# A change to a kernel

A Trainium2 kernel in Tile. Each change is traced through the code before it is run; then its result is given, and at the end why.

## The inputs

The reference program's inputs, by name, type and shape:

~~~text
x: float32 [64, 32, 512]
cond_128: float32 [64, 128]
fside_S_0: float32 [32]
L0_cond_W0: float32 [128, 128]
L0_cond_b0: float32 [128]
L0_cond_W1: float32 [128, 128]
L0_cond_b1: float32 [128]
L0_cond_W2: float32 [128, 8]
L0_cond_b2: float32 [8]
L0_cond_weight: float32 [8, 32, 32, 1]
L0_cond_bias_k: float32 [8, 32]
L0_attn_in_proj_w: float32 [10304, 512]
L0_attn_conv_weight: float32 [6144, 4]
L0_attn_conv_bias: float32 [6144]
L0_attn_dt_bias: float32 [64]
L0_attn_A_log: float32 [64]
L0_attn_D: float32 [64]
L0_attn_norm_weight: float32 [4096]
L0_attn_out_proj_w: float32 [512, 4096]
L0_cond2_weight: float32 [32, 8, 9]
L0_cond2_c_weight: float32 [32, 128]
L0_ffn_weight: float32 [512, 512]
L0_ffn_bias: float32 [512]
L0_ffn_centroids: float32 [64, 512]
L0_ffn_assignments: int32 [512]
~~~

## The kernel

This version passes the check below.

~~~python
from contextlib import ExitStack
import concourse.bass as bass
import concourse.tile as tile
from concourse import mybir
from concourse._compat import with_exitstack
F32 = mybir.dt.float32
F32R = mybir.dt.float32r
BF16 = mybir.dt.bfloat16
AF = mybir.ActivationFunctionType
ALU = mybir.AluOpType
AX = mybir.AxisListType
PSUM = bass.MemoryType.PSUM
DRAM = bass.MemoryType.DRAM
P = 128
NB = 64
L = 32
DM = 512
NG = 8
HPG = 8
NT = 4
TOK = 512
NBG = 4
KC = 4
EPS = 1e-05
THRESHOLD = 0.01
INV_TEMPERATURE = 10.0
@with_exitstack
def mamba_block_kernel(
    ctx: ExitStack,
    tc: tile.TileContext,
    x_in, pack1, pack2, wk, win, wdt, wout, tw, wf, bf, cent, asg, cl_in, out,
):
    nc = tc.nc
    const = ctx.enter_context(tc.tile_pool(name="const", bufs=1))
    dram = ctx.enter_context(tc.tile_pool(name="dram", bufs=1, space=DRAM))
    x1_d = [dram.tile([16, L, DM], F32, tag=f"x1_{t}", name=f"x1_{t}") for t in range(NT)]
    wsp_d = [
        dram.tile([P, 2, KC, P], F32, tag=f"wsp_{n}", name=f"wsp_{n}") for n in range(10 * NG)
    ]
    wos_d = [dram.tile([P, 2, KC, DM], F32, tag=f"wos_{g}", name=f"wos_{g}") for g in range(NG)]
    da_d = [dram.tile([P, 256], F32, tag=f"da_{t}", name=f"da_{t}") for t in range(NT)]
    PACK1 = (("condT", NB), ("w0", P), ("w1", P), ("w2", 8), ("b2", 8), ("b0", 1), ("b1", 1))
    PACK2 = (
        ("ident", P), ("cw", P), ("convw", 192), ("convb", 48), ("dsk", 32), ("nw", 32),
        ("same", L), ("pick", 8), ("bk", L), ("dtb", 1), ("alog", 1), ("fs", 1),
    )
    def packed(ap, fields, name, eng):
        n = sum(f[1] for f in fields)
        t = const.tile([P, n], F32, tag=name, name=name)
        eng.dma_start(out=t, in_=ap)
        r, at = {}, 0
        for k, m in fields:
            r[k] = t[:, at : at + m]
            at += m
        return r
    k1 = packed(pack1, PACK1, "pack1", nc.sync)
    ones = const.tile([P, P], F32, tag="ones", name="ones")
    nc.vector.memset(ones, 1.0)
    warm = const.tile([P, 1], F32, tag="warm", name="warm")
    nc.scalar.activation(warm, ones[:, 0:1], AF.Gelu)
    mhalf = const.tile([P, NBG], F32, tag="mhalf", name="mhalf")
    nc.vector.memset(mhalf, -0.5)
    main = ExitStack()
    sb = main.enter_context(tc.tile_pool(name="sb", bufs=1))
    ps = main.enter_context(tc.tile_pool(name="ps", bufs=1, space=PSUM))
    def bank(name, rows=P, cols=TOK):
        return ps.tile([rows, cols], F32, tag="mm", name=name, bufs=7)
    abd = const.tile([P, NBG, P], F32, tag="abd", name="abd")
    nc.vector.memset(abd, 0.0)
    bbd = const.tile([P, NBG, P], F32, tag="bbd", name="bbd")
    nc.vector.memset(bbd, 0.0)
    wk_s = const.tile([P, L, 8], F32, tag="wk_s", name="wk_s")
    nc.sync.dma_start(out=wk_s, in_=wk)
    acc_of = {}
    def load_acc(T):
        acc = sb.tile([P, NBG, DM], F32, tag="acc", name=f"acc{T}", bufs=2)
        nc.sync.dma_start(
            out=acc,
            in_=x_in[16 * T : 16 * T + 16].rearrange("(g b) s d -> (b s) g d", g=NBG),
        )
        acc_of[T] = acc
    load_acc(0)
    k2 = packed(pack2, PACK2, "pack2", nc.sync)
    ident, same, bk_s = k2["ident"], k2["same"], k2["bk"]
    convw_s = k2["convw"].rearrange("p (c k) -> p c k", k=4)
    convb_s, nw_s = k2["convb"], k2["nw"]
    xw = const.tile([P, NG, 4, 4], F32, tag="xw", name="xw")
    xb = const.tile([P, NG, 4], F32, tag="xb", name="xb")
    xd = const.tile([P, NG, 2], F32, tag="xd", name="xd")
    skip = const.tile([P, NG, 2, L], F32, tag="skip", name="skip")
    dta = const.tile([P, 2], F32, tag="dta", name="dta")
    wdt_s = sb.tile([P, KC, P], F32, tag="raw", name="wdt_s", bufs=4)
    nc.sync.dma_start(out=wdt_s, in_=wdt)
    h1_ps = ps.tile([P, NB], F32, tag="gs", name="h1_ps", bufs=1)
    nc.tensor.matmul(h1_ps, lhsT=k1["w0"], rhs=k1["condT"], start=True, stop=True)
    h1 = const.tile([P, NB], F32, tag="h1", name="h1")
    nc.scalar.activation(h1, h1_ps, AF.Gelu, bias=k1["b0"])
    h2_ps = ps.tile([P, NB], F32, tag="gs", name="h2_ps", bufs=1)
    nc.tensor.matmul(h2_ps, lhsT=k1["w1"], rhs=h1, start=True, stop=True)
    h2 = const.tile([P, NB], F32, tag="h2", name="h2")
    nc.scalar.activation(h2, h2_ps, AF.Gelu, bias=k1["b1"])
    agg_of = {}
    def attend(T):
        h2r = sb.tile([P, 16, L], F32, tag="y", name=f"h2r{T}", bufs=3)
        nc.vector.tensor_copy(
            h2r, h2[:, 16 * T : 16 * T + 16].unsqueeze(2).to_broadcast([P, 16, L])
        )
        lg_ps = bank(f"lg_ps{T}", P, 32).rearrange("p (g k) -> p g k", g=NBG)
        for bg in range(NBG):
            nc.tensor.matmul(
                lg_ps[:, bg, :],
                lhsT=h2r[:, 4 * bg : 4 * bg + 4, :].rearrange("p b i -> p (b i)"),
                rhs=k1["w2"],
                start=True,
                stop=True,
            )
        full = [P, NBG, 8]
        lg = sb.tile(full, F32, tag="lg", name=f"lg{T}", bufs=1)
        nc.vector.tensor_tensor(lg, lg_ps, k1["b2"].unsqueeze(1).to_broadcast(full), ALU.add)
        mx = sb.tile([P, NBG], F32, tag="mx", name=f"mx{T}", bufs=2)
        nc.vector.tensor_reduce(mx, lg, AX.X, ALU.max)
        nc.vector.tensor_tensor(lg, lg, mx.unsqueeze(2).to_broadcast(full), ALU.subtract)
        att = sb.tile(full, F32, tag="att", name=f"att{T}", bufs=1)
        nc.scalar.activation(att, lg, AF.Exp)
        sm = sb.tile([P, NBG], F32, tag="sm", name=f"sm{T}", bufs=2)
        nc.vector.tensor_reduce(sm, att, AX.X, ALU.add)
        nc.vector.reciprocal(sm, sm)
        nc.vector.tensor_tensor(att, att, sm.unsqueeze(2).to_broadcast(full), ALU.mult)
        agg = sb.tile([P, NBG, L], F32, tag="agg", name=f"agg{T}", bufs=1)
        nc.vector.tensor_tensor(lg, att, k2["pick"].unsqueeze(1).to_broadcast(full), ALU.mult)
        asel = sb.tile([P, NBG], F32, tag="asel", name=f"asel{T}", bufs=1)
        nc.vector.tensor_reduce(asel, lg, AX.X, ALU.add)
        tmps = {}
        for bg in (3, 0, 1, 2):
            tmp = sb.tile([P, L, 8], F32, tag="aggt", name=f"aggt{T}_{bg}", bufs=2)
            (nc.gpsimd if bg == 3 else nc.vector).tensor_tensor(
                tmp, wk_s, att[:, bg, :].unsqueeze(1).to_broadcast([P, L, 8]), ALU.mult
            )
            tmps[bg] = tmp
            if bg < 3:
                nc.vector.tensor_reduce(agg[:, bg, :], tmp, AX.X, ALU.add)
        agg_of[T] = nc.vector.tensor_reduce(agg[:, 3, :], tmps[3], AX.X, ALU.add).ins
        for q in range(4):
            r = slice(32 * q, 32 * q + 32)
            nc.scalar.copy(abd[r, :, r], agg[r])
            nc.gpsimd.tensor_tensor(
                bbd[r, :, r],
                asel[r].unsqueeze(2).to_broadcast([32, NBG, L]),
                bk_s[r, :].unsqueeze(1).to_broadcast([32, NBG, L]),
                ALU.mult,
            )
    def mm_split(o, a_hi, a_lo, b_hi, b_lo, n):
        last = 3 * n - 1
        j = 0
        for a, b in ((a_hi, b_hi), (a_lo, b_hi), (a_hi, b_lo)):
            for k in range(n):
                nc.tensor.matmul(o, lhsT=a(k), rhs=b(k), start=j == 0, stop=j == last)
                j += 1
    hid_of, cast_of = {}, {}
    def cond(T):
        acc = acc_of[T]
        hid = sb.tile([P, 2, KC, TOK], F32R, tag="hid", name=f"hid{T}", bufs=2)
        hid_hi, hid_lo = hid[:, 0], hid[:, 1]
        hid_of[T] = (hid_hi, hid_lo)
        for k in range(KC):
            h_ps = bank(f"h_ps{T}_{k}")
            for bg in range(NBG):
                nc.tensor.matmul(
                    h_ps[:, 128 * bg : 128 * bg + 128],
                    lhsT=acc[:, bg, 128 * k : 128 * k + 128],
                    rhs=abd[:, bg, :],
                    start=True,
                    stop=True,
                )
            if k == 0:
                b_ps = bank(f"b_ps{T}")
                nc.tensor.matmul(
                    b_ps, lhsT=ones, rhs=bbd.rearrange("p g t -> p (g t)"), start=True, stop=True
                )
                cb_t = sb.tile([P, TOK], F32, tag="y", name=f"cb{T}", bufs=3)
                nc.scalar.copy(cb_t, b_ps)
            h_sb = sb.tile([P, TOK], F32, tag="y", name=f"h_sb{T}_{k}", bufs=3)
            nc.vector.tensor_tensor(h_sb, h_ps, cb_t, ALU.add)
            cast_of[T] = nc.scalar.copy(hid_hi[:, k, :], h_sb).ins
            nc.vector.tensor_tensor(
                hid_lo[:, k, :], h_sb, hid_hi[:, k, :].bitcast(F32), ALU.subtract
            )
            yield
    ctxT = const.tile([P, NB], F32, tag="ctxT", name="ctxT")
    wdt_hi = const.tile([P, 2, KC, P], F32R, tag="wdt_hi", name="wdt_hi")
    wdt_lo = const.tile([P, 2, KC, P], F32R, tag="wdt_lo", name="wdt_lo")
    e1 = const.tile([P, 1], F32, tag="e1", name="e1")
    e2 = const.tile([P, 1], F32, tag="e2", name="e2")
    def setup_x():
        cwx = k2["convw"][:, 0:128].rearrange("p (g q k) -> p q g k", q=4, k=4)
        cbx = convb_s[:, 0:32].rearrange("p (g q) -> p q g", q=4)
        cdx = k2["dsk"].rearrange("p (g q) -> p q g", q=4)
        for q in range(4):
            r = slice(32 * q, 32 * q + 32)
            for c in range(4):
                a = slice(32 * c, 32 * c + 32)
                nc.gpsimd.tensor_copy(xw[r, :, c, :], cwx[a, q])
                nc.gpsimd.tensor_copy(xb[r, :, c], cbx[a, q])
            for f in range(2):
                nc.gpsimd.tensor_copy(xd[r, :, f], cdx[64 * f : 64 * f + 32, q])
        for f in range(2):
            nc.gpsimd.tensor_tensor(
                skip[:, :, f, :],
                xd[:, :, f].unsqueeze(2).to_broadcast([P, NG, L]),
                same.unsqueeze(1).to_broadcast([P, NG, L]),
                ALU.mult,
            )
    def setup_rest():
        at = sum(w for _, w in PACK2[:-3])
        for q in range(4):
            for hh in range(2):
                for f in range(2):
                    r = 32 * q + 16 * hh + 8 * f
                    nc.sync.dma_start(
                        out=dta[r : r + 8], in_=pack2[2 * q + f : 64 : 8, at : at + 2]
                    )
        wz = sb.tile([P, 2, KC, P], F32, tag="dt", name="wz", bufs=1)
        nc.vector.memset(wz, 0.0)
        wv = wdt_s[:, :, 0:64].rearrange("p k (g q f) -> p f k q g", q=4, f=2)
        for hh in range(2):
            dst = wz[:, hh].rearrange("p k (q h f g) -> p h f k q g", q=4, h=2, f=2)
            for f in range(2):
                nc.vector.tensor_copy(dst[:, hh, f], wv[:, f])
        nc.scalar.copy(wdt_hi, wz)
        nc.vector.tensor_tensor(wdt_lo, wz, wdt_hi.bitcast(F32), ALU.subtract)
        ac = const.tile([P, 2], F32, tag="ac", name="ac")
        nc.vector.tensor_scalar(ac[:, 0:1], dta[:, 1:2], 88.0, None, ALU.min)
        nc.vector.tensor_scalar(ac[:, 1:2], dta[:, 1:2], 88.0, 0.0, ALU.subtract, ALU.max)
        nc.vector.tensor_scalar(ac[:, 1:2], ac[:, 1:2], 80.0, None, ALU.min)
        nc.scalar.activation(e1, ac[:, 0:1], AF.Exp)
        nc.scalar.activation(e2, ac[:, 1:2], AF.Exp)
        ct_ps = ps.tile([P, NB], F32, tag="gs", name="ct_ps", bufs=1)
        nc.tensor.matmul(ct_ps, lhsT=k2["cw"], rhs=k1["condT"], start=True, stop=True)
        nc.vector.tensor_scalar(ctxT, ct_ps, k2["fs"], None, ALU.add)
    dtt_of, m_of = {}, {}
    def dt_mm(T):
        hid_hi, hid_lo = hid_of[T]
        d_ps = bank(f"d_ps{T}")[:, 0:256]
        n = 0
        for a, b in ((wdt_hi, hid_hi), (wdt_lo, hid_hi), (wdt_hi, hid_lo)):
            for hh in range(2):
                for k in range(KC):
                    nc.tensor.matmul(
                        d_ps, lhsT=a[:, hh, k, :], rhs=b[:, k, 256 * hh : 256 * hh + 256],
                        start=n == 0, stop=n == 23,
                    )
                    n += 1
        return d_ps
    def dt_stage(T):
        d_ps = dt_mm(T)
        w = sb.tile([P, 5, 256], F32, tag="dt", name=f"dt{T}", bufs=1)
        v, e, s, q, m = (w[:, n] for n in range(5))
        nc.vector.tensor_scalar(v, d_ps, dta[:, 0:1], None, ALU.add)
        nc.scalar.activation(e, v, AF.Abs)
        nc.scalar.activation(e, e, AF.Exp, scale=-1.0)
        yield
        nc.vector.tensor_scalar(s, e, 2.0, None, ALU.add)
        nc.vector.reciprocal(s, s)
        nc.vector.tensor_tensor(s, s, e, ALU.mult)
        nc.vector.tensor_tensor(e, s, s, ALU.mult)
        yield
        nc.vector.tensor_scalar(q, e, 1.0 / 15.0, None, ALU.mult)
        for c in (13.0, 11.0, 9.0, 7.0, 5.0, 3.0):
            nc.vector.scalar_tensor_tensor(q, q, 1.0 / c, e, ALU.add, ALU.mult)
            if c in (11.0, 5.0):
                yield
        nc.vector.scalar_tensor_tensor(q, q, 1.0, s, ALU.add, ALU.mult)
        nc.vector.tensor_scalar(v, v, 0.0, None, ALU.max)
        yield
        nc.vector.scalar_tensor_tensor(v, q, 2.0, v, ALU.mult, ALU.add)
        nc.vector.tensor_scalar(m, v, e1, 1.0e4, ALU.mult, ALU.min)
        nc.vector.tensor_scalar(m, m, e2, 200.0, ALU.mult, ALU.min)
        nc.scalar.activation(m, m, AF.Exp, scale=-1.0)
        nc.vector.memset(m.rearrange("h (b t) -> h b t", t=L)[:, :, 0:1], 0.0)
        m_of[T] = m
        dtt = sb.tile([P, 8, L], F32, tag="dtt", name=f"dtt{T}", bufs=2)
        nc.vector.transpose(dtt.rearrange("p b j -> p (b j)"), v)
        dtt_of[T] = dtt.rearrange("p b (h g) -> p h b g", h=4)
        yield
    def da_store(T):
        nc.sync.dma_start(out=da_d[T], in_=m_of.pop(T))
    ORDER = [("B", 0), ("C", 0), ("x", 0), ("z", 0), ("x", 1), ("z", 1),
             ("x", 2), ("z", 2), ("x", 3), ("z", 3)]
    def chunk_id(g, kind, c):
        if kind == "z":
            return 4 * g + c
        if kind == "x":
            return 32 + 4 * g + c
        return (64 if kind == "B" else 72) + g
    raws = {}
    splits = {}
    def w_tile(n):
        return sb.tile([P, 2, KC, P], F32R, tag="wsp", name=f"wsp{n}", bufs=7)
    def w_load(n):
        i, c = divmod(n, 10)
        if i >= NT * NG:
            return
        if i >= NG:
            w = w_tile(n)
            nc.sync.dma_start(out=w.bitcast(F32), in_=wsp_d[n % (10 * NG)])
            splits[n] = w
            return
        w = sb.tile([P, KC, P], F32, tag="raw", name=f"w{n}", bufs=4)
        kind, k = ORDER[c]
        if kind == "x":
            for q in range(4):
                nc.sync.dma_start(
                    out=w[:, :, 32 * q : 32 * q + 32],
                    in_=win[32 + 4 * i + q][:, :, 32 * k : 32 * k + 32],
                )
        else:
            nc.sync.dma_start(out=w, in_=win[chunk_id(i, kind, k)])
        raws[n] = w
    ahead = [0]
    def w_ahead(n):
        while ahead[0] <= n + (5 if ahead[0] < 10 * NG else 6):
            w_load(ahead[0])
            ahead[0] += 1
    def w_split(n):
        if n >= NG * 10:
            return
        w = raws.pop(n)
        t = w_tile(n)
        nc.scalar.copy(t[:, 0], w)
        nc.gpsimd.tensor_tensor(t[:, 1], w, t[:, 0].bitcast(F32), ALU.subtract)
        splits[n] = t
    keep = []
    state = {}
    def chunk(i, c):
        n = 10 * i + c
        g = i % NG
        kind, k = ORDER[c]
        st = state[i]
        w_ahead(n)
        with tc.issue_after(cast_of[0]):
            w_split(n + 3)
        for m, t in keep:
            nc.sync.dma_start(out=wsp_d[m], in_=t.bitcast(F32))
        keep.clear()
        w2 = splits.pop(n)
        if i < NG:
            keep.append((n, w2))
        hi, lo = w2[:, 0], w2[:, 1]
        hid_hi, hid_lo = hid_of[i // NG]
        o = bank(f"mm{n}")
        mm_split(
            o,
            lambda q: hi[:, q, :],
            lambda q: lo[:, q, :],
            lambda q: hid_hi[:, q, :],
            lambda q: hid_lo[:, q, :],
            KC,
        )
        tag, bufs = {"B": ("B", 2), "C": ("C", 2), "x": ("x", 4), "z": ("z", 6)}[kind]
        t = sb.tile([P, TOK], F32, tag=tag, name=f"{kind}{n}", bufs=bufs)
        if kind == "z":
            nc.scalar.activation(t, o, AF.Silu)
        else:
            if kind == "x":
                taps, bias = xw[:, g, k, :], xb[:, g, k : k + 1]
            else:
                cc = chunk_id(g, kind, k) - 32
                taps, bias = convw_s[:, cc, :], convb_s[:, cc : cc + 1]
            nc.scalar.activation(t, o, AF.Identity, bias=bias, scale=taps[:, 3:4])
            ov = o.rearrange("p (b t) -> p b t", t=L)
            tv = t.rearrange("p (b t) -> p b t", t=L)
            for d in (1, 2, 3):
                nc.vector.scalar_tensor_tensor(
                    tv[:, :, d:],
                    ov[:, :, : L - d],
                    taps[:, 3 - d : 4 - d],
                    tv[:, :, d:],
                    ALU.mult,
                    ALU.add,
                )
            nc.scalar.activation(t, t, AF.Silu)
        st[(kind, k)] = t
    def flip(i, k):
        st = state[i]
        t = st.pop(("x", k))
        if k == 0:
            st["xs"] = sb.tile([P, 16, 4, L], F32, tag="xs", name=f"xs{i}", bufs=1)
        nc.vector.transpose(st["xs"][:, :, k], t.rearrange("p (n t) -> p n t", t=L))
    def da_load(i):
        T, g = divmod(i, NG)
        da = sb.tile([P, 4, 256], F32, tag="da", name=f"da{i}", bufs=1)
        for q in range(4):
            src = da_d[T][32 * q : 32 * q + 32].rearrange("(h g) x -> g h x", g=NG)[g]
            nc.sync.dma_start(
                out=da[32 * q : 32 * q + 32], in_=src.partition_broadcast(32)
            )
        state[i]["da"] = da
    def scan(i):
        T, g = divmod(i, NG)
        st = state[i]
        src = sb.tile([P, 4, 8, L], F32, tag="src", name=f"src{i}", bufs=1)
        nc.gpsimd.tensor_tensor(
            src,
            dtt_of[T][:, :, :, g].unsqueeze(3).to_broadcast([P, 4, 8, L]),
            same.unsqueeze(1).unsqueeze(1).to_broadcast([P, 4, 8, L]),
            ALU.mult,
        )
        flat = src.rearrange("p h b t -> p (h b t)")
        nc.vector.tensor_tensor_scan(
            flat, st.pop("da").rearrange("p h x -> p (h x)"), flat, 0.0, ALU.mult, ALU.add
        )
        st["dec"] = src
    def gram(i, hh):
        st = state[i]
        if hh == 0:
            st["g_ps"] = ps.tile([P, 16, L], F32, tag="gs", name=f"g_ps{i}", bufs=1)
        b, c = st[("B", 0)], st[("C", 0)]
        for n in range(8 * hh, 8 * hh + 8):
            at = slice(32 * n, 32 * n + 32)
            for q in range(4):
                nc.tensor.matmul(
                    st["g_ps"][32 * q : 32 * q + 32, n, :],
                    lhsT=b[:, at], rhs=c[:, at], start=True, stop=True,
                )
    def decay(i):
        st = state[i]
        dec = st["dec"].rearrange("p (h f) b t -> p h f (b t)", h=2)
        gv = st.pop("g_ps").rearrange("p (h b) t -> p h (b t)", h=2)
        nc.vector.tensor_tensor(
            dec, dec, gv.unsqueeze(2).to_broadcast([P, 2, 2, 256]), ALU.mult
        )
        for f in range(2):
            d = st["dec"].rearrange("p (h f) b t -> p f h b t", h=2)[:, f]
            nc.vector.tensor_tensor(
                d,
                d,
                skip[:, i % NG, f].unsqueeze(1).unsqueeze(1).to_broadcast([P, 2, 8, L]),
                ALU.add,
            )
    def y_part(i, a, e):
        st = state[i]
        if a == 0:
            st["y"] = [bank(f"y{i}_{q}") for q in range(4)]
        for n in range(a, e):
            hh, b = divmod(n, 8)
            for f in range(2):
                for q in range(4):
                    r = slice(32 * q, 32 * q + 32)
                    nc.tensor.matmul(
                        st["y"][q][64 * f : 64 * f + 64, 32 * n : 32 * n + 32],
                        lhsT=st["xs"][r, n, 2 * f : 2 * f + 2].rearrange("p e x -> p (e x)"),
                        rhs=st["dec"][r, 2 * hh + f, b, :],
                        start=True,
                        stop=True,
                    )
    def yend(i, c):
        g = i % NG
        st = state[i]
        cc = 4 * g + c
        y = st["y"][c]
        y2 = sb.tile([P, TOK], F32, tag="y2", name=f"y2{i}_{c}", bufs=3)
        nc.scalar.activation(y2, y, AF.Square)
        z = st.pop(("z", c))
        nc.vector.scalar_tensor_tensor(
            z, y, nw_s[:, cc : cc + 1], z, ALU.mult, ALU.mult
        )
        if c == 0:
            st["y2"] = y2
            st["yhi"] = sb.tile([P, 4, TOK], F32R, tag="yhi", name=f"yhi{i}", bufs=1)
            st["ylo"] = sb.tile([P, 4, TOK], F32R, tag="ylo", name=f"ylo{i}", bufs=1)
        else:
            nc.gpsimd.tensor_tensor(y2, st["y2"], y2, ALU.add)
            st["y2"] = y2
        hi, lo = st["yhi"][:, c, :], st["ylo"][:, c, :]
        nc.scalar.copy(hi, z)
        nc.vector.tensor_tensor(lo, z, hi.bitcast(F32), ALU.subtract)
    def sumsq(i):
        st = state[i]
        ys = st.pop("y2")
        yt = sb.tile([P, 16, L], F32, tag="y2", name=f"yt{i}", bufs=3)
        nc.vector.transpose(yt.rearrange("p b c -> p (b c)"), ys)
        part = sb.tile([P, 16], F32, tag="part", name=f"part{i}", bufs=2)
        nc.vector.tensor_reduce(part, yt, AX.X, ALU.add)
        st["part"] = part
    def sumsq2(i):
        st = state[i]
        part = st.pop("part")
        s_ps = bank(f"s_ps{i}", P, NBG)
        pv = part.rearrange("p (g b) -> p b g", b=4)
        for q in range(4):
            nc.tensor.matmul(
                s_ps[32 * q : 32 * q + 32, :], lhsT=same, rhs=pv[:, q, :], start=True, stop=True
            )
        var = sb.tile([P, NBG], F32, tag="var", name=f"var{i}", bufs=2)
        nc.vector.tensor_scalar(var, s_ps, 1.0 / 512.0, EPS, ALU.mult, ALU.add)
        r = sb.tile([P, NBG], F32, tag="r", name=f"r{i}", bufs=2)
        nc.gpsimd.tensor_tensor(r, var, mhalf, ALU.pow)
        st["r"] = r
    wo_of, wo_new = {}, []
    def wo_load(i):
        T, g = divmod(i, NG)
        t = sb.tile([P, 2, 4, DM], F32R, tag="wo", name=f"wo{i}", bufs=1)
        wo_of[i] = (t[:, 0], t[:, 1])
        if T:
            for h in range(2):
                nc.sync.dma_start(out=t[:, h].bitcast(F32), in_=wos_d[g][:, h])
            return
        for k in range(4):
            w = sb.tile([P, DM], F32, tag="raw", name=f"wor{i}_{k}", bufs=4)
            nc.sync.dma_start(out=w, in_=wout[g, :, k, :])
            nc.scalar.copy(t[:, 0, k, :], w)
            nc.gpsimd.tensor_tensor(t[:, 1, k, :], w, t[:, 0, k, :].bitcast(F32), ALU.subtract)
        wo_new.append((g, t))
    def wo_store():
        for g, t in wo_new:
            nc.sync.dma_start(out=wos_d[g], in_=t.bitcast(F32))
        wo_new.clear()
    def outp(i, bg):
        T, g = divmod(i, NG)
        st = state[i]
        hi, lo = wo_of[i]
        c = slice(128 * bg, 128 * bg + 128)
        o = bank(f"o{i}_{bg}")
        mm_split(
            o,
            lambda k: st["yhi"][:, k, c],
            lambda k: st["ylo"][:, k, c],
            lambda k: hi[:, k, :],
            lambda k: lo[:, k, :],
            4,
        )
        st[("o", bg)] = o
    def outp_end(i, bg):
        T, g = divmod(i, NG)
        st = state[i]
        o = st.pop(("o", bg))
        acc = acc_of[T]
        nc.vector.scalar_tensor_tensor(
            acc[:, bg, :], o, st["r"][:, bg : bg + 1], acc[:, bg, :], ALU.mult, ALU.add
        )
        if g == NG - 1:
            nc.gpsimd.dma_start(
                out=x1_d[T][4 * bg : 4 * bg + 4].rearrange("b s d -> (b s) d"),
                in_=acc[:, bg, :],
            )
    w_ahead(-2)
    attend(0)
    w_ahead(-1)
    p_of, c2_of, ffn = {}, {}, {}
    hits = {}
    def p_load(j):
        pr = sb.tile([P, 4, 130], F32, tag="raw", name=f"pr{j}", bufs=4)
        T, jj = divmod(j, 4)
        nc.vector.memset(pr[:, :, 0:1], 0.0)
        nc.vector.memset(pr[:, :, 129:130], 0.0)
        for f in range(4):
            nc.sync.dma_start(
                out=pr[32 * f : 32 * f + 32, :, 1:129],
                in_=x1_d[T][4 * jj : 4 * jj + 4, :, 128 * f : 128 * f + 128].rearrange(
                    "b s m -> s b m"
                ),
            )
        p_of[j] = pr
    def split_load(src, shape, name, tg, bufs):
        raw = sb.tile(shape, F32, tag="raw", name=name + "r", bufs=4)
        nc.sync.dma_start(out=raw, in_=src)
        hi = sb.tile(shape, F32R, tag=tg, name=name + "h", bufs=bufs)
        lo = sb.tile(shape, F32R, tag=tg, name=name + "l", bufs=bufs)
        nc.scalar.copy(hi, raw)
        nc.gpsimd.tensor_tensor(lo, raw, hi.bitcast(F32), ALU.subtract)
        ffn[name] = (hi, lo)
    def ffn_start():
        split_load(tw, [P, 3, P], "tw", "x", 4)
        for j in range(3):
            p_load(j)
        p_split(0)
        p_split(1)
        ffn["qsel"] = const.tile([P, 16], F32, tag="qsel", name="qsel")
        ffn["ones"] = const.tile([P, P], BF16, tag="ones_b", name="ones_b")
        nc.vector.memset(ffn["ones"], 1.0)
    def p_split(j):
        pr = p_of.pop(j)
        t = sb.tile([P, 2, 4, 130], F32R, tag="wsp", name=f"ps{j}", bufs=7)
        hi, lo = t[:, 0], t[:, 1]
        nc.scalar.copy(hi, pr)
        nc.gpsimd.tensor_tensor(lo, pr, hi.bitcast(F32), ALU.subtract)
        ffn[("p", j)] = (hi, lo)
    def c2_tiles(T):
        if T < 2:
            t = sb.tile([P, 2, 4, TOK], F32R, tag="hid", name=f"c2_{T}", bufs=2)
            return t[:, 0], t[:, 1]
        tags = (("xs", 1), ("acc", 2)) if T == 2 else (("yhi", 1), ("ylo", 1))
        return tuple(
            sb.tile([P, 4, TOK], F32R, tag=tg, name=f"c2_{T}_{tg}", bufs=nb) for tg, nb in tags
        )
    def conv(j):
        if j + 3 < 16:
            p_load(j + 3)
        if j + 2 < 16:
            p_split(j + 2)
        tw_hi, tw_lo = ffn["tw"]
        hi, lo = ffn.pop(("p", j))
        o = bank(f"cv{j}").rearrange("p (b m) -> p b m", b=4)
        mm_split(
            o,
            lambda k: tw_hi[:, k, :],
            lambda k: tw_lo[:, k, :],
            lambda k: hi[:, :, k : k + 128],
            lambda k: lo[:, :, k : k + 128],
            3,
        )
        c2 = sb.tile([P, 4, P], F32, tag="BC"[j % 2], name=f"c2s{j}", bufs=2)
        nc.vector.tensor_tensor(
            c2, o, ctxT[:, 4 * j : 4 * j + 4].unsqueeze(2).to_broadcast([P, 4, P]), ALU.add
        )
        ffn[("c2", j)] = c2
    def c2_xpose(j):
        T, jj = divmod(j, 4)
        c2 = ffn.pop(("c2", j))
        if jj == 0:
            c2_of[T] = c2_tiles(T)
        o = bank(f"ctp{j}").rearrange("p (b f o) -> p b f o", b=4, f=4)
        for b in range(4):
            nc.tensor.transpose(o[:, b].rearrange("p f o -> p (f o)"), c2[:, b, :], ident)
        src = o.rearrange("p b f o -> p f b o")
        cols = slice(128 * jj, 128 * jj + 128)
        hi, lo = (t[:, :, cols].rearrange("p f (b o) -> p f b o", o=L) for t in c2_of[T])
        nc.scalar.copy(hi, src)
        nc.vector.tensor_tensor(lo, src, hi.bitcast(F32), ALU.subtract)
    def route(T):
        ct_hi, ct_lo = ffn["ct"]
        c2_hi, c2_lo = c2_of[T]
        o = bank(f"lo{T}", 64)
        mm_split(
            o,
            lambda k: ct_hi[:, k, :],
            lambda k: ct_lo[:, k, :],
            lambda k: c2_hi[:, k, :],
            lambda k: c2_lo[:, k, :],
            4,
        )
        ls = sb.tile([64, TOK], F32, tag="y2", name=f"ls{T}", bufs=3)
        nc.scalar.copy(ls, o)
        ffn[("ls", T)] = ls
    def route2(T):
        ls = ffn.pop(("ls", T))
        t_ps = ps.tile([P, NBG, 64], F32, tag="gs", name=f"lt{T}", bufs=1)
        for bg in range(NBG):
            nc.tensor.transpose(
                t_ps[:, bg, :], ls[:, 128 * bg : 128 * bg + 128], ident[:64, :64]
            )
        full = [P, NBG, 64]
        mx = sb.tile([P, NBG], F32, tag="mx", name=f"rmx{T}", bufs=2)
        nc.vector.tensor_reduce(mx, t_ps, AX.X, ALU.max)
        d = sb.tile(full, F32, tag="aggt", name=f"d{T}", bufs=2)
        nc.vector.tensor_tensor(d, t_ps, mx.unsqueeze(2).to_broadcast(full), ALU.subtract)
        nc.scalar.activation(d, d, AF.Exp, scale=INV_TEMPERATURE)
        sm = sb.tile([P, NBG], F32, tag="sm", name=f"rsm{T}", bufs=2)
        nc.vector.tensor_reduce(sm, d, AX.X, ALU.add)
        nc.vector.reciprocal(sm, sm)
        nc.vector.tensor_tensor(d, d, sm.unsqueeze(2).to_broadcast(full), ALU.mult)
        hit = sb.tile(full, BF16, tag="hit", name=f"hit{T}", bufs=4)
        nc.vector.tensor_scalar(hit, d, THRESHOLD, None, ALU.is_gt)
        nc.vector.tensor_reduce(ffn["qsel"][:, 4 * T : 4 * T + 4], hit, AX.X, ALU.max)
        hits[T] = hit
    units = [lambda j=j: conv(j) for j in range(4)]
    for j in range(16):
        units.append(lambda j=j: c2_xpose(j))
        if j < 12:
            units.append(lambda j=j: conv(j + 4))
        if j % 4 == 0 and j:
            units.append(lambda j=j: route(j // 4 - 1))
        if j % 4 == 1 and j > 1:
            units.append(lambda j=j: route2(j // 4 - 1))
    def unit(n=1):
        for _ in range(n):
            units.pop(0)()
    NI = NT * NG
    def out_step(i, bg):
        outp(i, bg)
        if bg == 0:
            sumsq2(i)
        outp_end(i, bg)
        if bg == 3:
            state.pop(i)
            wo_of.pop(i)
    order = ExitStack()
    order.enter_context(
        tc.manual_schedule(engines={mybir.EngineType.PE, mybir.EngineType.SP})
    )
    w_split(0)
    with tc.issue_after(agg_of[0]):
        setup_rest()
    for _ in cond(0):
        pass
    dt_steps = dt_stage(0)
    next(dt_steps)
    with tc.issue_after(cast_of[0]):
        w_split(1)
        w_split(2)
    setup_x()
    cond_steps = iter(())
    for i in range(NI):
        j = i - 1
        T, g = divmod(i, NG)
        state[i] = {}
        chunk(i, 0)
        if i and g == 0:
            da_store(T)
        chunk(i, 1)
        if i == 0:
            for _ in dt_steps:
                pass
        if j >= 0:
            y_part(j, 6, 11)
        chunk(i, 2)
        chunk(i, 3)
        if i:
            da_load(i)
        if j >= 0:
            y_part(j, 11, 16)
            yend(j, 0)
        chunk(i, 4)
        flip(i, 0)
        gram(i, 0)
        wo_store()
        if j >= 0:
            yend(j, 1)
        if g == 6 and T + 1 < NT:
            cond_steps = cond(T + 1)
        if g == 7 and T + 1 < NT:
            dt_steps = dt_stage(T + 1)
        chunk(i, 5)
        if i == 0:
            da_store(0)
            da_load(0)
        scan(i)
        if j >= 0:
            yend(j, 2)
        next(cond_steps, None)
        next(dt_steps, None)
        if g == 5 and T + 1 < NT:
            attend(T + 1)
            load_acc(T + 1)
        chunk(i, 6)
        flip(i, 1)
        gram(i, 1)
        if j >= 0:
            yend(j, 3)
            sumsq(j)
        decay(i)
        next(dt_steps, None)
        chunk(i, 7)
        if j >= 0:
            out_step(j, 0)
        next(cond_steps, None)
        next(dt_steps, None)
        chunk(i, 8)
        flip(i, 2)
        if j >= 0:
            out_step(j, 1)
        next(cond_steps, None)
        next(dt_steps, None)
        if i == NI - 1:
            ffn_start()
        chunk(i, 9)
        flip(i, 3)
        next(dt_steps, None)
        if j >= 0:
            out_step(j, 2)
            out_step(j, 3)
        next(cond_steps, None)
        next(dt_steps, None)
        y_part(i, 0, 6)
        wo_load(i)
    j = NI - 1
    unit(1)
    y_part(j, 6, 11)
    unit(1)
    y_part(j, 11, 16)
    for c in range(4):
        yend(j, c)
    sumsq(j)
    unit(2)
    split_load(cent, [P, 4, 64], "ct", "z", 6)
    unit(4)
    for bg in range(4):
        out_step(j, bg)
    wf_t = sb.tile([P, 2, 4, DM], F32R, tag="wo", name="wf_t", bufs=1)
    wf_hi, wf_lo = wf_t[:, 0], wf_t[:, 1]
    for k in range(4):
        unit(2)
        wr = sb.tile([P, DM], F32, tag="raw", name=f"wfr{k}", bufs=4)
        nc.sync.dma_start(out=wr, in_=wf[:, k, :])
        nc.scalar.copy(wf_hi[:, k, :], wr)
        nc.gpsimd.tensor_tensor(wf_lo[:, k, :], wr, wf_hi[:, k, :].bitcast(F32), ALU.subtract)
    asg_i = sb.tile([64, DM], mybir.dt.int32, tag="y2", name="asg_i", bufs=3)
    nc.sync.dma_start(out=asg_i, in_=asg.partition_broadcast(64))
    cl = const.tile([64, 2], F32, tag="cl", name="cl")
    nc.sync.dma_start(out=cl, in_=cl_in)
    asg_f = sb.tile([64, DM], F32, tag="y2", name="asg_f", bufs=3)
    nc.vector.tensor_copy(asg_f, asg_i)
    br = sb.tile([P, 2, DM], F32, tag="da", name="br", bufs=1)
    bias_b, rsel = br[:, 0], br[:, 1]
    nc.sync.dma_start(out=bias_b, in_=bf.partition_broadcast(P))
    unit(len(units))
    oh = sb.tile([64, DM], BF16, tag="B", name="oh", bufs=2)
    nc.vector.tensor_scalar(oh, asg_f, cl[:, 0:1], None, ALU.is_equal)
    oh2 = sb.tile([64, DM], BF16, tag="B", name="oh2", bufs=2)
    nc.vector.tensor_scalar(oh2, asg_f, cl[:, 1:2], None, ALU.is_equal)
    nc.vector.tensor_tensor(oh, oh, oh2, ALU.max)
    fo, x1t = {}, {}
    def x1_load(j):
        T, jj = divmod(j, 4)
        tg, nb = (("raw", 4), ("x", 4))[j % 2]
        x1 = sb.tile([P, DM], F32, tag=tg, name=f"x1s{j}", bufs=nb)
        nc.sync.dma_start(
            out=x1, in_=x1_d[T][4 * jj : 4 * jj + 4].rearrange("b s d -> (b s) d")
        )
        x1t[j] = x1
    def dense(j, lo=0, hi=DM):
        T, jj = divmod(j, 4)
        cols = slice(128 * jj, 128 * jj + 128)
        c2_hi, c2_lo = c2_of[T]
        o = bank(f"fo{j}_{lo}")[:, : hi - lo]
        mm_split(
            o,
            lambda k: c2_hi[:, k, cols],
            lambda k: c2_lo[:, k, cols],
            lambda k: wf_hi[:, k, lo:hi],
            lambda k: wf_lo[:, k, lo:hi],
            4,
        )
        fo[(j, lo)] = o
    for j in range(6):
        x1_load(j)
    dense(0)
    route(3)
    dense(1)
    route2(3)
    dense(2)
    cnt_ps = ps.tile([64, 2], F32, tag="gs", name="cnt_ps", bufs=1)
    for n in range(16):
        nc.tensor.matmul(
            cnt_ps, lhsT=hits[n // 4][:, n % 4, :], rhs=ffn["ones"][:, 0:2],
            start=n == 0, stop=n == 15,
        )
    csel = const.tile([64, 1], F32, tag="csel", name="csel")
    nc.vector.tensor_scalar(csel, cnt_ps[:, 0:1], 0.5, None, ALU.is_gt)
    crep = const.tile([64, P], BF16, tag="crep", name="crep")
    nc.vector.tensor_scalar(crep, ffn["ones"][:64, :], csel, None, ALU.mult)
    dense(3)
    r_ps = ps.tile([P, DM], F32, tag="gs", name="r_ps", bufs=1)
    nc.tensor.matmul(r_ps, lhsT=crep, rhs=oh, start=True, stop=True)
    nc.scalar.copy(rsel, r_ps)
    bm = sb.tile([P, DM], F32, tag="dt", name="bm", bufs=1)
    nc.vector.tensor_tensor(bm, bias_b, rsel, ALU.mult)
    def finish(j, lo=0, hi=DM):
        q = ffn["qsel"][:, j : j + 1]
        o = fo.pop((j, lo))
        x1 = x1t[j]
        nc.vector.scalar_tensor_tensor(
            x1[:, lo:hi], bm[:, lo:hi], q, x1[:, lo:hi], ALU.mult, ALU.add
        )
        d = sb.tile([P, hi - lo], F32, tag="y", name=f"fd{j}_{lo}", bufs=3)
        nc.vector.scalar_tensor_tensor(d, o, q, rsel[:, lo:hi], ALU.mult, ALU.mult)
        nc.vector.tensor_tensor(d, d, x1[:, lo:hi], ALU.add)
        nc.sync.dma_start(
            out=out[4 * j : 4 * j + 4].rearrange("b s d -> (b s) d")[:, lo:hi], in_=d
        )
    for j in range(4, 16):
        if j + 2 < 16:
            x1_load(j + 2)
        finish(j - 4)
        if j < 15:
            dense(j)
    dense(15, 0, 256)
    for j in range(12, 15):
        finish(j)
    dense(15, 256, 512)
    finish(15, 0, 256)
    finish(15, 256, 512)
    order.close()
    main.close()
_INS = ["x_in", "pack1", "pack2", "wk", "win", "wdt", "wout", "tw", "wf", "bf", "cent", "asg", "cl_in"]
def _layout(inputs):
    import numpy as np
    g = {k: np.asarray(v) for k, v in inputs.items()}
    def dperm(a, axis):
        a = np.moveaxis(a, axis, -1)
        s = a.shape
        a = a.reshape(s[:-1] + (128, 4)).swapaxes(-1, -2).reshape(s)
        return np.moveaxis(a, -1, axis)
    def col(v):
        return v.reshape(-1, 1)
    r = {}
    r["x_in"] = dperm(g["x"], 2)
    r["wk"] = np.tile(g["L0_cond_weight"][..., 0].transpose(2, 1, 0), (4, 1, 1))
    bk = np.zeros((32, 32), np.float32)
    bk[:8] = g["L0_cond_bias_k"]
    g1 = [
        g["cond_128"].T, g["L0_cond_W0"], g["L0_cond_W1"], g["L0_cond_W2"],
        np.tile(g["L0_cond_b2"], (128, 1)), col(g["L0_cond_b0"]), col(g["L0_cond_b1"]),
    ]
    r["pack1"] = np.concatenate(g1, axis=1)
    g2 = [
        np.eye(128, dtype=np.float32),
        np.tile(g["L0_cond2_c_weight"].T, (1, 4)),
        g["L0_attn_conv_weight"].reshape(48, 128, 4).transpose(1, 0, 2).reshape(128, 192),
        g["L0_attn_conv_bias"].reshape(48, 128).T,
        np.repeat(g["L0_attn_D"], 64).reshape(32, 128).T,
        g["L0_attn_norm_weight"].reshape(32, 128).T,
        np.tile(np.eye(32, dtype=np.float32), (4, 1)),
        np.tile(np.eye(32, 8, dtype=np.float32), (4, 1)),
        np.tile(bk, (4, 1)),
        col(np.tile(g["L0_attn_dt_bias"], 2)),
        col(np.tile(g["L0_attn_A_log"], 2)),
        col(np.tile(g["fside_S_0"], 4)),
    ]
    r["pack2"] = np.concatenate(g2, axis=1)
    w = dperm(g["L0_attn_in_proj_w"], 1)
    r["win"] = w[:10240].reshape(80, 128, 4, 128).transpose(0, 3, 2, 1)
    r["wdt"] = np.tile(w[10240:].reshape(64, 4, 128).transpose(2, 1, 0), (1, 1, 2))
    r["wout"] = dperm(g["L0_attn_out_proj_w"], 0).T.reshape(8, 4, 128, 512).transpose(0, 2, 1, 3)
    cw9 = g["L0_cond2_weight"]
    tw = np.zeros((4, 32, 3, 4, 32), np.float32)
    for f in range(4):
        for d in range(3):
            for f2 in range(4):
                k = 4 + 4 * (d - 1) + f - f2
                if 0 <= k < 9:
                    for q in range(4):
                        s = slice(8 * q, 8 * q + 8)
                        tw[f, s, d, f2, s] = cw9[s, :, k].T
    r["tw"] = tw.reshape(128, 3, 128)
    wf = dperm(dperm(g["L0_ffn_weight"], 0), 1)
    r["wf"] = wf.T.reshape(4, 128, 512).transpose(1, 0, 2)
    r["bf"] = dperm(g["L0_ffn_bias"], 0)
    r["cent"] = dperm(g["L0_ffn_centroids"], 1).T.reshape(4, 128, 64).transpose(1, 0, 2)
    r["asg"] = dperm(g["L0_ffn_assignments"], 0)
    c = np.arange(64, dtype=np.float32)
    r["cl_in"] = np.stack([c, np.arange(-64, 0).astype(np.float32)], axis=1)
    return {k: np.ascontiguousarray(v) for k, v in r.items()}
def kernel(**inputs):
    import numpy as _np
    import concourse.bacc as _bacc
    import concourse.tile as _tile
    from concourse import mybir as _mybir
    from concourse.bass_utils import run_bass_kernel_spmd as _run
    nc = _bacc.Bacc("TRN2", target_bir_lowering=False, num_devices=1)
    arrays, args = {}, []
    laid = _layout(inputs)
    for name in _INS:
        a = laid[name]
        arrays[f"in_{name}_dram"] = a
        args.append(
            nc.dram_tensor(f"in_{name}_dram", a.shape, _mybir.dt.from_np(a.dtype), kind="ExternalInput").ap()
        )
    args.append(
        nc.dram_tensor("out_0_dram", (64, 32, 512), _mybir.dt.from_np(_np.dtype("float32")), kind="ExternalOutput").ap()
    )
    with _tile.TileContext(nc) as tc:
        mamba_block_kernel(tc, *args)
    r = _run(nc, [arrays], core_ids=[0])
    o = r.results[0]["out_0_dram"].reshape(64, 32, 4, 128)
    return _np.ascontiguousarray(o.transpose(0, 1, 3, 2)).reshape(64, 32, 512)
~~~

## The check

Each version is built for the chip and then run in the instruction-level simulator with its race detector on. The run must end, and the outputs must be finite and agree with the reference within bounds. A version can fail by a data race, a semaphore race, a deadlock, NaN or inf, wrong values, a read of memory that it has not written, or a refusal by the build. The simulator fills memory that was never written with NaN and refuses most reads of bytes that still belong to an earlier tile. Tile gives a tile its slot at its first write; tiles of one tag take their slots in the order in which the code first writes them, while other ready work may be reordered; a deadlock over slots is found when the kernel is built.

## Change 1, to the kernel above

~~~diff
--- before.py
+++ after.py
@@ -34,6 +34,7 @@
     const = ctx.enter_context(tc.tile_pool(name="const", bufs=1))
     dram = ctx.enter_context(tc.tile_pool(name="dram", bufs=1, space=DRAM))
     x1_d = [dram.tile([16, L, DM], F32, tag=f"x1_{t}", name=f"x1_{t}") for t in range(NT)]
+    x1p_d = [dram.tile([4, P, 4, P], F32, tag=f"x1p_{t}", name=f"x1p_{t}") for t in range(NT)]
     wsp_d = [
         dram.tile([P, 2, KC, P], F32, tag=f"wsp_{n}", name=f"wsp_{n}") for n in range(10 * NG)
     ]
@@ -543,24 +544,58 @@
                 out=x1_d[T][4 * bg : 4 * bg + 4].rearrange("b s d -> (b s) d"),
                 in_=acc[:, bg, :],
             )
+            rows = x1p_d[T][bg].rearrange("(s f) b m -> b s f m", f=4)
+            for b in range(4):
+                nc.gpsimd.dma_start(
+                    out=rows[b],
+                    in_=acc[32 * b : 32 * b + 32, bg, :].rearrange("s (f m) -> s f m", f=4),
+                )
     w_ahead(-2)
     attend(0)
     w_ahead(-1)
     p_of, c2_of, ffn = {}, {}, {}
     hits = {}
     def p_load(j):
-        pr = sb.tile([P, 4, 130], F32, tag="raw", name=f"pr{j}", bufs=4)
+        pr = sb.tile([P, 4, 130], F32, tag="wsp", name=f"pr{j}", bufs=7)
         T, jj = divmod(j, 4)
         nc.vector.memset(pr[:, :, 0:1], 0.0)
         nc.vector.memset(pr[:, :, 129:130], 0.0)
-        for f in range(4):
+        nc.sync.dma_start(out=pr[:, :, 1:129], in_=x1p_d[T][jj])
+        p_of[j] = pr
+    tww = const.tile([P, 3, 32], F32, tag="tww", name="tww")
+    ctxr = const.tile([P, 8, 2, 2, 2], F32, tag="ctxr", name="ctxr")
+    def turned_setup():
+        twr = sb.tile([P, 3, P], F32, tag="raw", name="twr", bufs=4)
+        rows = tw.rearrange("(f s) d n -> s f (d n)", f=4)
+        for k in range(32):
             nc.sync.dma_start(
-                out=pr[32 * f : 32 * f + 32, :, 1:129],
-                in_=x1_d[T][4 * jj : 4 * jj + 4, :, 128 * f : 128 * f + 128].rearrange(
-                    "b s m -> s b m"
-                ),
-            )
-        p_of[j] = pr
+                out=twr[4 * k : 4 * k + 4].rearrange("f d n -> f (d n)"), in_=rows[k]
+            )
+        for q in range(4):
+            r = slice(32 * q, 32 * q + 32)
+            nc.gpsimd.tensor_copy(
+                tww[r].rearrange("p d (f c) -> p d f c", f=4),
+                twr[r].rearrange("p d (f o) -> p d f o", f=4)[:, :, :, 8 * q : 8 * q + 8],
+            )
+        back = sb.tile([P, 4, P], F32, tag="y", name="back", bufs=3)
+        turn = sb.tile([P, 4, P], F32, tag="y", name="turn", bufs=3)
+        by_o = ident.rearrange("p (f q c) -> p q f c", f=4, q=4)
+        by_q = ident.rearrange("p (q f c) -> p q f c", f=4, q=4)
+        for r in range(4):
+            bo = back[:, r].rearrange("p (f q c) -> p q f c", f=4, q=4)
+            bq = turn[:, r].rearrange("p (q f c) -> p q f c", f=4, q=4)
+            for q in range(4):
+                nc.gpsimd.tensor_copy(bo[:, q], by_q[:, (q + r) % 4])
+                nc.gpsimd.tensor_copy(bq[:, (q + r) % 4], by_o[:, q])
+        ffn["back"] = back
+        ct = ctxT.rearrange("p (j e h b) -> p j e h b", e=2, h=2, b=2)
+        o = bank("turn_ps")[:, 0:NB].rearrange("p (r j b) -> p r j b", r=4, b=2)
+        for r in range(4):
+            nc.tensor.matmul(
+                o[:, r], lhsT=turn[:, r], rhs=ct[:, :, r // 2, r % 2], start=True, stop=True
+            )
+        for r in range(4):
+            nc.vector.tensor_copy(ctxr[:, :, r // 2, r % 2], o[:, r])
     def split_load(src, shape, name, tg, bufs):
         raw = sb.tile(shape, F32, tag="raw", name=name + "r", bufs=4)
         nc.sync.dma_start(out=raw, in_=src)
@@ -570,21 +605,11 @@
         nc.gpsimd.tensor_tensor(lo, raw, hi.bitcast(F32), ALU.subtract)
         ffn[name] = (hi, lo)
     def ffn_start():
-        split_load(tw, [P, 3, P], "tw", "x", 4)
-        for j in range(3):
+        for j in range(6):
             p_load(j)
-        p_split(0)
-        p_split(1)
         ffn["qsel"] = const.tile([P, 16], F32, tag="qsel", name="qsel")
         ffn["ones"] = const.tile([P, P], BF16, tag="ones_b", name="ones_b")
         nc.vector.memset(ffn["ones"], 1.0)
-    def p_split(j):
-        pr = p_of.pop(j)
-        t = sb.tile([P, 2, 4, 130], F32R, tag="wsp", name=f"ps{j}", bufs=7)
-        hi, lo = t[:, 0], t[:, 1]
-        nc.scalar.copy(hi, pr)
-        nc.gpsimd.tensor_tensor(lo, pr, hi.bitcast(F32), ALU.subtract)
-        ffn[("p", j)] = (hi, lo)
     def c2_tiles(T):
         if T < 2:
             t = sb.tile([P, 2, 4, TOK], F32R, tag="hid", name=f"c2_{T}", bufs=2)
@@ -593,27 +618,35 @@
         return tuple(
             sb.tile([P, 4, TOK], F32R, tag=tg, name=f"c2_{T}_{tg}", bufs=nb) for tg, nb in tags
         )
-    def conv(j):
-        if j + 3 < 16:
-            p_load(j + 3)
-        if j + 2 < 16:
-            p_split(j + 2)
-        tw_hi, tw_lo = ffn["tw"]
-        hi, lo = ffn.pop(("p", j))
-        o = bank(f"cv{j}").rearrange("p (b m) -> p b m", b=4)
-        mm_split(
-            o,
-            lambda k: tw_hi[:, k, :],
-            lambda k: tw_lo[:, k, :],
-            lambda k: hi[:, :, k : k + 128],
-            lambda k: lo[:, :, k : k + 128],
-            3,
-        )
-        c2 = sb.tile([P, 4, P], F32, tag="BC"[j % 2], name=f"c2s{j}", bufs=2)
-        nc.vector.tensor_tensor(
-            c2, o, ctxT[:, 4 * j : 4 * j + 4].unsqueeze(2).to_broadcast([P, 4, P]), ALU.add
-        )
-        ffn[("c2", j)] = c2
+    def conv(n):
+        js = (2 * n, 2 * n + 1)
+        src = [p_of.pop(j) for j in js]
+        o = [bank(f"cv{j}").rearrange("p (b m) -> p b m", b=4) for j in js]
+        for d in range(3):
+            for r in range(4):
+                e, h = divmod(r, 2)
+                bs = slice(2 * h, 2 * h + 2)
+                for q in range(4):
+                    at = 32 * ((q + r) % 4)
+                    rows = slice(32 * q, 32 * q + 32)
+                    nc.tensor.matmul(
+                        o[e][at : at + 32, bs, :],
+                        lhsT=tww[rows, d, :],
+                        rhs=src[e][rows, bs, d : d + 128],
+                        start=d == 0,
+                        stop=d == 2,
+                    )
+        cx = ctxr.rearrange("p j e h b -> p (j e) (h b)")
+        for e, j in enumerate(js):
+            tg, nb = (("B", 2), ("C", 2), ("x", 4), ("x", 4))[j % 4]
+            c2 = sb.tile([P, 4, P], F32, tag=tg, name=f"c2s{j}", bufs=nb)
+            nc.vector.tensor_tensor(
+                c2, o[e], cx[:, j].unsqueeze(2).to_broadcast([P, 4, P]), ALU.add
+            )
+            ffn[("c2", j)] = c2
+        for j in (2 * n + 6, 2 * n + 7):
+            if j < 16:
+                p_load(j)
     def c2_xpose(j):
         T, jj = divmod(j, 4)
         c2 = ffn.pop(("c2", j))
@@ -621,7 +654,11 @@
             c2_of[T] = c2_tiles(T)
         o = bank(f"ctp{j}").rearrange("p (b f o) -> p b f o", b=4, f=4)
         for b in range(4):
-            nc.tensor.transpose(o[:, b].rearrange("p f o -> p (f o)"), c2[:, b, :], ident)
+            nc.tensor.transpose(
+                o[:, b].rearrange("p f o -> p (f o)"),
+                c2[:, b, :],
+                ffn["back"][:, 2 * (j % 2) + b // 2, :],
+            )
         src = o.rearrange("p b f o -> p f b o")
         cols = slice(128 * jj, 128 * jj + 128)
         hi, lo = (t[:, :, cols].rearrange("p f (b o) -> p f b o", o=L) for t in c2_of[T])
@@ -663,11 +700,11 @@
         nc.vector.tensor_scalar(hit, d, THRESHOLD, None, ALU.is_gt)
         nc.vector.tensor_reduce(ffn["qsel"][:, 4 * T : 4 * T + 4], hit, AX.X, ALU.max)
         hits[T] = hit
-    units = [lambda j=j: conv(j) for j in range(4)]
+    units = [lambda n=n: conv(n) for n in range(2)]
     for j in range(16):
         units.append(lambda j=j: c2_xpose(j))
-        if j < 12:
-            units.append(lambda j=j: conv(j + 4))
+        if j % 2 and j < 12:
+            units.append(lambda j=j: conv(j // 2 + 2))
         if j % 4 == 0 and j:
             units.append(lambda j=j: route(j // 4 - 1))
         if j % 4 == 1 and j > 1:
@@ -761,6 +798,8 @@
             out_step(j, 1)
         next(cond_steps, None)
         next(dt_steps, None)
+        if i == NI - 3:
+            turned_setup()
         if i == NI - 1:
             ffn_start()
         chunk(i, 9)
~~~

### Trace

1. The hunks in order.
- `x1p_d`: four DRAM tiles [4, P, 4, P].
- `outp_end`: for g == 7, four extra gpsimd DMAs from `acc` into `x1p_d[T][bg]`.
- `p_load`: tag "raw" becomes "wsp" (7 slots), with one DMA from `x1p_d[T][jj]`.
- `turned_setup`: `tww`, `ctxr`, `twr` (raw), `back` and `turn` (tag y), and one "mm" bank.
- `ffn_start`: six `p_load` calls; `p_split` and the "tw" split are gone.
- `conv(n)`: two images, two banks, 32x32 fp32 matmuls; c2 goes to tags B, C, x, x; loads of 2n+6 and 2n+7.
- `c2_xpose`: permutation from `ffn["back"]`.
- `units`: eight convs, in a new order. `turned_setup` is called at i = 29.

2. Layout of `x1p_d`. The view `"(s f) b m -> b s f m"` puts (s, f) at row 4s+f. The store `rows[b]` has shape [32, 4, 128], and so does `acc[32*b:32*b+32, bg, :]` split into f and m. For b = 0, s = 31, f = 3 the row is 127. The four DMAs cover b = 0..3, so every byte of the slice is written. The source keeps partitions in dim 0. This closes.

3. `twr` must use the same row order. `rows[k]` is [4, 384] and lands in partitions 4k..4k+3, giving row 4s+f, for k = 0..31 all 128 rows. `tww[r]` for quadrant q takes output columns 8q..8q+8 of each f block. A row in quadrant q holds s = 8q..8q+7, and tw couples only equal q. K = 32 and M = 32 per matmul are therefore sufficient, and the omitted blocks are zero.

4. Are `back` and `turn` still held when tag y is needed? The last `cond` is T = 3, stepped at i = 22. The setup runs at i = 29 and takes two of three slots. The next users are the `fd` tiles in `finish`, after all the transposes that read `back`. No cycle forms. `back` columns: `bo[:, q] = by_q[:, (q+r)%4]` maps input partition (q+r)%4, f, c to column f, q, c, which undoes the rotated rows. `turn` maps ctx rows the opposite way. Both read `ident`, which was loaded long before.

5. Slots of "wsp". `ffn_start` at i = 31 precedes `chunk(31, 9)`. All loads up to n = 319 have been issued by then, because `w_ahead` runs six ahead, and chunk 318 is already emitted. One live weight tile (319) plus six `pr` tiles makes seven. After `conv(0)` frees pr0 and pr1, `p_load(6)` and `p_load(7)` take slots whose readers are already emitted. No slot cycle appears. The tile sizes are 520 floats in slots of 1024 or more, so space does not grow there. The x tag gets c2s2 and c2s3 after the x chunks have been consumed by `flip`, which also closes.

6. Accumulation bits in `conv`. For e = 0, r = 0 writes bs = 0:2 and r = 1 writes bs = 2:4 of one bank, and each r visits all four quadrants. Quadrant 1 sees:
- d=0, r=0, q=1: start, columns 0..255.
- d=0, r=1, q=0: start, columns 256..511.
- d=1, r=0, q=1: no start, columns 0..255.

The Trainium skill's PSUM page says a `first_mm` matmul clears the written bits of the whole 2 KiB bank on the quadrants it writes. The second start therefore clears the bits of columns 0..255. The d = 1 matmul finds them clear and overwrites, so tap d = 0 is lost for h = 0. The same happens for e = 1 with r = 2 and 3. By that page this is a certain numerical fault on a chip, finite in itself.

7. Row tiles in one bank. In the same sequence row tile 1 (r=0, q=1) and row tile 0 (r=1, q=0) both write quadrant 1 of `o[0]`, with only PE queue order between them. That page says two TensorE writes from different row tiles into one bank and quadrant can collide. `y_part` gives each q its own bank; here they share one. This is a possible conflict, dependent on timing and on whether the detector models it.

8. Who writes `x1p_d[T][jj]` before each `p_load`? The new list, from the loop: conv0, conv1, x0, x1, conv2, x2, x3, conv3, x4, route0, x5, conv4, and so on. The tail calls:
- `unit(1)`: conv0, loads 6, 7.
- `unit(1)`: conv1, loads 8, 9.
- `unit(2)`: x0, x1.
- `unit(4)`: conv2 (loads 10, 11), x2, x3, conv3.

`conv(3)` loads 2*3+6 = 12 and 13. `divmod(12, 4)` is (3, 0), so it reads `x1p_d[3][0]`, and 13 reads `x1p_d[3][1]`.

9. The writers of `x1p_d[3]` sit in `outp_end(i, bg)` under `if g == NG - 1` with T = 3, which is i = 31 only. In the loop `out_step` is called with j = i - 1, at most 30. `out_step(31, bg)` appears only in `for bg in range(4): out_step(j, bg)`, after `unit(4)`. The loads of 12 and 13 thus precede every write of that DRAM tile in program order. A dependency can only run from read to later write, so the later store waits for the load and cannot supply it.

10. Was this true of the old order? The eight old units were conv0..3, x0, conv4, x1, conv5, whose furthest load was 5+3 = 8, T = 2. T = 2 is stored at i = 24 through `out_step(23, ...)`. The new pairwise prefetch of six images goes past that point. Images 0..11 are safe; 12 and 13 are not. Images 14 and 15 load at conv4, after the stores.

11. Weighing. The load of `x1p_d[3][0]` from memory that nothing has written is certain on every schedule, and may be met already when Tile meets a tile read before its first write. If it is let through, it brings NaN into `pr12`. The lost tap of step 6 is also certain. The row-tile conflict of step 7 is possible and would come earlier in the run if detected. The forecast is a failure by a read of never-written memory.

Verdict before the run: it reads memory that it has not written, or goes out of bounds (chance of passing: 2 in 100).

### Result

The version failed with a data race.

~~~text
PsumBankConflict: PSUM bank conflict (core 0): PE WRITE(cv0_17478) and the earlier PE WRITE(cv0_17478) both use PSUM bank 1, partitions 32-63, and nothing orders them: the earlier instruction is PE instruction #11705 and engine PE is only synchronized with PE instructions through #11631. PSUM collision: two Tensor Engine matmuls from different row tiles (stationary operands at SBUF partitions 32 and 0, tiling mode 32x32) write the same PSUM bank quadrant (partitions 32-63 and 32-63) without ordering. The PE array runs different row tiles of one tiling mode concurrently; on trn2 this is NRT error 1004 (PSUM_COLLISION) at 4 or more fp32 columns per matmul and silently wrong sums at 1-2 columns.
Prior Instruction I-17481 :  PE Matmult out=[dt.float32@cv0_17478_set+16384:[[512, 32], [1, 256]]] in=[dt.float32@pr0_17352_set+16640:[[520, 32], [130, 2], [1, 128]], dt.float32@tww_262_set+3072:[[96, 32], [1, 32]]] start_tensor_calc=True stop_tensor_calc=False tile_size=(32, 32) tile_position=(32, 32) 
Current Instruction I-17484 :  PE Matmult out=[dt.float32@cv0_17478_set+16640:[[512, 32], [1, 256]]] in=[dt.float32@pr0_17352_set+260:[[520, 32], [130, 2], [1, 128]], dt.float32@tww_262_set:[[96, 32], [1, 32]]] start_tensor_calc=True stop_tensor_calc=False tile_size=(32, 32) tile_position=(0, 32) 
~~~

## Trying a fix

Step 7 found it: row tiles 32 and 0 both write `cv0` quadrant 32-63. Giving each row tile its own bank supplies the separation, keeps all sixteen tiles, and also cures step 6; with four y banks held, one comes from "gs". `unit(3)` cures step 9's early loads.

~~~diff
--- before.py
+++ after.py
@@ -622,5 +622,7 @@
         js = (2 * n, 2 * n + 1)
         src = [p_of.pop(j) for j in js]
-        o = [bank(f"cv{j}").rearrange("p (b m) -> p b m", b=4) for j in js]
+        o = [bank(f"cv{n}_{q}", P, 256) for q in range(3)]
+        o.append(ps.tile([P, 256], F32, tag="gs", name=f"cv{n}_3", bufs=1))
+        o = [t.rearrange("p (b m) -> p b m", b=2) for t in o]
         for d in range(3):
             for r in range(4):
@@ -631,5 +633,5 @@
                     rows = slice(32 * q, 32 * q + 32)
                     nc.tensor.matmul(
-                        o[e][at : at + 32, bs, :],
+                        o[q][at : at + 32],
                         lhsT=tww[rows, d, :],
                         rhs=src[e][rows, bs, d : d + 128],
@@ -641,7 +643,15 @@
             tg, nb = (("B", 2), ("C", 2), ("x", 4), ("x", 4))[j % 4]
             c2 = sb.tile([P, 4, P], F32, tag=tg, name=f"c2s{j}", bufs=nb)
-            nc.vector.tensor_tensor(
-                c2, o[e], cx[:, j].unsqueeze(2).to_broadcast([P, 4, P]), ALU.add
-            )
+            for h in range(2):
+                bs = slice(2 * h, 2 * h + 2)
+                for q in range(4):
+                    at = 32 * ((q + 2 * e + h) % 4)
+                    rows = slice(at, at + 32)
+                    nc.vector.tensor_tensor(
+                        c2[rows, bs, :],
+                        o[q][rows],
+                        cx[rows, j, bs].unsqueeze(2).to_broadcast([32, 2, P]),
+                        ALU.add,
+                    )
             ffn[("c2", j)] = c2
         for j in (2 * n + 6, 2 * n + 7):
@@ -823,5 +833,5 @@
     unit(2)
     split_load(cent, [P, 4, 64], "ct", "z", 6)
-    unit(4)
+    unit(3)
     for bg in range(4):
         out_step(j, bg)
~~~

Bank q now takes only row tile q, and each of its quadrants holds one accumulation group, so no start clears another. Three "mm" banks beside four y banks make seven, and "gs" is free after `decay`. Images 12 and 13 load after their stores. The remaining risks are the sixteen quadrant adds per pair and the permutation passed to `transpose`, which has not run yet. A pass is likelier than not. Chance of passing: 77 in 100.

The patched version passed the check.

The pass confirms the packed convolutions end to end. The patch cures the fault: each row tile has its own bank, and no chip run was made. It gives up the full-width add, eight quadrant adds per image instead, and uses half of each bank's columns. `conv(3)` no longer runs ahead of the last `out_step` calls. The "gs" bank and `unit(3)` were not tested alone.

## Why change 1 failed

The deciding rule stands in the message and in the Trainium skill's PSUM page: two TensorE writes from different row tiles of one tiling mode into one bank and quadrant need ordering, and queue order is not enough. Before the change, `conv` ran full-height matmuls with one row tile.

A chip would be harmed too: the page measured error 1004 at 4 or more fp32 columns, and here there are 256.

The trace in hindsight. Step 7 held the cause but called it "a possible conflict, dependent on timing and on whether the detector models it". The order is missing on every schedule, and `y_part`, with one bank per q, showed the precaution.

Step 11 noted that the conflict of step 7 would come earlier in the run, but still ranked by the certainty of steps 6 and 9. `conv(0)` runs before the loads that `conv(3)` issues: `pr12` needs a "wsp" slot, and with seven slots that requires tile 319 and pr0 to pr5 to be released, so `conv(0)` has finished. Its remark that Tile may meet the unwritten read first was unsupported; the run got as far as `cv0`.

Steps 8 and 9 recount correctly: images 12 and 13 are loaded before `out_step(31, bg)`. The patched version lacks this fault, since `unit(3)` leaves `conv(3)` to the `wf` loop, after the stores. Step 6 also holds by the page and is gone: bank q now has one accumulation group in each quadrant. Neither failure was run.

To carry over. When small matmuls are packed into row and column tiles, tabulate (bank, quadrant) against the stationary operand's start partition; two row tiles of one tiling mode in one cell, with no wait between them, can collide. Then rank the faults by which instruction runs first.
